# Masked cross-attention with residual, then top-2 mixture-of-experts feed-forward layer

A Trainium2 kernel in raw Bass, and a series of changes to it. Each change is traced through the code, then its result is given.

The first phase runs layer norm, masked cross-attention, output projection and top-2 routing per sequence, and places token rows into per-expert regions of `lists`. After `A.close()` the second phase loops over `NTILE` tiles of 256 rows: SP loads rows, weights and bias, PE transposes rows and runs both matrix products, ScalarE applies Gelu and copies high parts, and VectorE computes low parts and adds the bias. Rows, raw weights and split weights alternate between two buffers, and bias rows rotate over three in `b2_in`. Each `Step` wraps one semaphore and its issued count; `need` makes an engine wait for a count, by default all that has been issued so far, and emits nothing when that count was already waited for. At the end GpSimd gathers two result rows per token and VectorE adds them, weighted by the gates, to `x2`.

## The inputs

The reference program's inputs, by name, type and shape:

~~~text
x: float32 [8, 256, 256]
ctx_1024: float32 [8, 256, 256]
mask_BxS2_bf1: bool [8, 256]
mask_BxSxS2_bf1: bool [8, 256, 256]
L0_xattn_Wq: float32 [256, 256]
L0_xattn_Wk: float32 [256, 256]
L0_xattn_Wv: float32 [256, 256]
L0_xattn_Wo: float32 [256, 256]
L0_xattn_bo: float32 [256]
L0_ffn_w_gate: float32 [8, 256]
L0_ffn_W1: float32 [8, 256, 1024]
L0_ffn_b1: float32 [8, 1024]
L0_ffn_W2: float32 [8, 1024, 256]
L0_ffn_b2: float32 [8, 256]
~~~

## The kernel

This version passes the check below. Parts that the changes do not touch are left out, as marked.

~~~python
from contextlib import ExitStack
import numpy as np
import concourse.bass as bass
from concourse import mybir
F32 = mybir.dt.float32
F32R = mybir.dt.float32r
BF16 = mybir.dt.bfloat16
U8 = mybir.dt.uint8
I32 = mybir.dt.int32
I16 = mybir.dt.int16
ALU = mybir.AluOpType
ACT = mybir.ActivationFunctionType
AX = mybir.AxisListType
P = 128
LN_EPS = 1e-5
BIG = 2.0 ** 100
FAR = 2.0 ** 17
class Step:
    def __init__(self, ctx, nc, name, by=1):
        self.sem, self.by, self.count, self.waited = ctx.enter_context(nc.semaphore(name)), by, 0, {}
    def did(self, instruction):
        instruction.then_inc(self.sem, self.by)
        self.count += self.by
def need(engine, step, count=None):
    count = step.count if count is None else count
    if count > step.waited.get(engine, 0):
        engine.wait_ge(step.sem, count)
        step.waited[engine] = count
class Queue:
    def __init__(self, engine):
        self.engine, self.kept = engine, []
    def _keep(self, call, args, kwargs):
        entry = Entry(call, args, kwargs)
        self.kept.append(entry)
        return entry
    def matmul(self, *args, **kwargs):
        return self._keep(self.engine.matmul, args, kwargs)
    def transpose(self, *args, **kwargs):
        return self._keep(self.engine.transpose, args, kwargs)
    def wait_ge(self, *args):
        return self._keep(self.engine.wait_ge, args, {})
    def write(self, masked):
        for entry in self.kept:
            kwargs = dict(entry.kwargs)
            unmasked = kwargs.pop("unmasked", {})
            if not masked:
                if unmasked is None:
                    continue
                kwargs.update(unmasked)
            instruction = entry.call(*entry.args, **kwargs)
            for sem, by in entry.raised:
                instruction.then_inc(sem, by)
class Entry:
    def __init__(self, call, args, kwargs):
        self.call, self.args, self.kwargs, self.raised = call, args, kwargs, []
    def then_inc(self, sem, by):
        self.raised.append((sem, by))
def build(nc, x, ctxT, pad, pad_c_in, mask, maskT, WqT_in, WkT_in, WvT_in, WoT_in, bo, wgT_in, W1, b1T_in, W2, b2, out):
    pe, dve, act, pool, sp = nc.tensor, nc.vector, nc.scalar, nc.gpsimd, nc.sync
    NB, L, E = x.shape
    NE, _, F = W1.shape
    D = 16
    H = E // D
    TT = L // P
    KC = E // P
    NT = NB * TT
    HALF = 4 * D
    MQ = H * HALF // P
    MF = F // P
    OQ = 4
    OS = P // OQ
    SCALE = 1.0 / float(np.sqrt(D))
    TS = 256
    TOP = 2
    REGION = NT * P + TS
    EXTRA = (TOP * NT * P - NE) // TS
    NTILE = NE + EXTRA
    MORE = NT * P // TS - 1
    assert TT == 2 and KC == 2 and H == 16 and MQ == 8
    x_d = x.rearrange("n (t p) e -> n p t e", p=P)
    c_d = ctxT.rearrange("n (k p) l -> n p k l", p=P)
# ... lines 82 to 84 left out
    lists = nc.dram_tensor("lists", [NE * REGION, E], F32, kind="Internal").ap()
    results = nc.dram_tensor("results", [NTILE * TS, E], F32, kind="Internal").ap()
    top = ExitStack()
    with top:
        def step(name, by=1):
            return Step(top, nc, name, by)
        def sb(ctx, name, shape, dt=F32):
            return ctx.enter_context(nc.sbuf_tensor(name, shape, dt))
        ident = sb(top, "ident", [P, P])
        x2 = sb(top, "x2", [P, NT, E])
        b1T = sb(top, "b1T", [P, NE * MF])
        less = sb(top, "less", [P, NE, NE])
        base = sb(top, "base", [P, NE])
# ... lines 98 to 103 left out
        w1_in = [sb(top, "w1_in0", [P, KC, F])]
        w2_in = [sb(top, "w2_in0", [P, MF, E])]
        A = ExitStack()
        bank = [A.enter_context(nc.psum_tensor(f"bank{i}", [P, 512], F32)) for i in range(8)]
        s1_bank, s2_bank, pv_bank = bank[0:2], bank[2:4], bank[4]
        MISC = (5, 6, 7)
# ... lines 110 to 135 left out
        Q = [sb(A, f"Q{i}", [P, MQ, L], F32R) for i in range(3)]
        K = [sb(A, f"K{i}", [P, MQ, L], F32R) for i in range(3)]
        V = [sb(A, f"V{i}", [P, TT, H, OS]) for i in range(3)]
# ... lines 139 to 170 left out
        ld_w.did(act.dma_start(b1T[:], b1T_in))
        ld_w.did(act.dma_start(bo_b[:], bo.rearrange("(o e) -> o e", o=1).to_broadcast([P, E])))
        ld_w.did(act.dma_start(pad_c[:], pad_c_in))
        ld_w.did(act.dma_start(pad_r[:].rearrange("p n l -> p (n l)"), pad.rearrange("(o n) l -> o (n l)", o=1)
                               .to_broadcast([P, NB * L])))
        made = {}
        def load(n):
            need(sp, dve_ln)
            need(sp, pool_ln)
            need(sp, pool_x2)
            need(sp, act_misc)
            need(sp, dve_lo)
            need(sp, act_bq)
            need(sp, dve_bk)
            ld_c[n % 2].did(sp.dma_start(cin[n % 2][:], c_d[n]))
            ld_x[n % 2].did(sp.dma_start(xin[n % 2][:], x_d[n]))
            ld_m[n % 2].did(sp.dma_start(min_[n % 2][:, 0], m_d[n]))
            ld_m[n % 2].did(sp.dma_start(min_[n % 2][:, 1], mT_d[n]))
# ... lines 189 to 223 left out
        need(dve, dve_c)
        dve_c.did(dve.tensor_scalar(sel[:], rows16[:].rearrange("p (h o) -> p h o", o=1).to_broadcast([P, H, P]),
                                    rowsm[:], None, ALU.mult))
        features = ident[:].rearrange("p (s o d) -> p s o d", o=1, d=D).to_broadcast([P, P // D, 2, D])
        for part in range(2):
            for other in range(2):
# ... lines 230 to 247 left out
        def take():
            if not turns:
                turns.append(given.pop(0))
            b = turns.pop(0)
            for stage, count in readers[b]:
                need(pe, stage, count)
            return b
        def claim():
            while not turns:
                yield
            return take()
        def give(b):
            readers[b] = ((act_misc, act_misc.count), (dve_misc, dve_misc.count))
            given.append(b)
        def parts(src, hi, lo):
            act_misc.did(act.activation(hi, src, ACT.Copy))
            need(dve, act_misc)
            dve_misc.did(dve.tensor_tensor(lo, src, hi.bitcast(F32), ALU.subtract))
# ... lines 266 to 289 left out
        OT = [[sb(A, f"OT{i}{q}", [P, L]) for q in range(H // OQ)] for i in range(2)]
# ... lines 291 to 306 left out
        def wait_made(tag):
            while tag not in made:
                yield
            for stage, count in made[tag]:
                need(pe, stage, count)
        read = {}
        def turn_rows(source, src, tag, dst):
# ... lines 314 to 327 left out
            if len(dst) == 2:
                parts(v, dst[0][:], dst[1][:])
            else:
                act_misc.did(act.activation(dst[0][:], v, ACT.Copy))
            give(b)
# ... lines 333 to 335 left out
        def split_ctx(n):
            need(act, ld_c[n % 2])
            need(act, pe_misc, read.get(("c", n - 1), 0))
            act_misc.did(act.activation(cT[0][:], cin[n % 2][:], ACT.Copy))
            need(dve, ld_c[n % 2])
            need(dve, act_misc)
            dve_lo.did(dve.tensor_tensor(cT[1][:], cin[n % 2][:], cT[0][:].bitcast(F32), ALU.subtract))
            here = ((act_misc, act_misc.count), (dve_lo, dve_lo.count))
            yield
            made["c", n] = here
        def product(o, lhs, rhs):
            terms = [(lhs[a], rhs[c], kc) for kc in range(KC) for a, c in ((0, 0), (0, 1), (1, 0))]
            for j, (l, r, kc) in enumerate(terms):
                i = pe.matmul(o, l(kc), r(kc), start=(j == 0), stop=(j == len(terms) - 1))
            return i
        def norm(n, which, src, dst, last_read):
            need(dve, pool_ln)
            for t in range(TT):
                dve_ln.did(dve.bn_stats(stats[which][:, t], src[:, t]))
            yield
            need(dve, dve_ln)
            for t in range(TT):
                dve_ln.did(dve.bn_aggr(mv[which][:, t], stats[which][:, t]))
            need(pool, dve_ln)
            pool_ln.did(pool.tensor_scalar(ve[which][:], mv[which][:, :, 1], LN_EPS, None, ALU.add))
            need(pool, pool_ln)
            pool_ln.did(pool.tensor_tensor(rstd[which][:], ve[which][:], half[:], ALU.pow))
            here = pool_ln.count
            yield
# ... lines 365 to 367 left out
            for t in range(TT):
                dve_ln.did(dve.tensor_scalar(dst[:, t], src[:, t], mv[which][:, t, 0:1], rstd[which][:, t:t + 1],
                                             ALU.subtract, ALU.mult))
            here = ((dve_ln, dve_ln.count),)
            yield
            made[("xn", "x2n")[which], n] = here
        def norm1(n):
            need(dve, ld_x[n % 2])
            need(pool, ld_x[n % 2])
            need(pool, ld_w)
            for t in range(TT):
                pool_x2.did(pool.tensor_tensor(x2[:, n * TT + t], xin[n % 2][:, t], bo_b[:], ALU.add))
            yield from norm(n, 0, xin[n % 2], xn, ("xn", n - 1))
        def masks(n):
            need(act, ld_m[n % 2])
            need(act, dve_misc, weights_done)
            need(act, pe_s1, max(n - 2, 0) * H)
            for t in range(TT):
                act_bq.did(act.activation(Bq[n % 3][:, t], min_[n % 2][:, 0, t], ACT.Identity, bias=nbig[:],
# ... lines 387 to 389 left out
            need(dve, ld_m[n % 2])
            need(dve, pe_s2, max(n - 2, 0) * H)
            dve_bk.did(dve.scalar_tensor_tensor(
                Bk[n % 3][:], min_[n % 2][:, 1], BIG, padR[:, n:n + 1].to_broadcast([P, TT, L]), ALU.mult, ALU.add))
            yield
            need(dve, act_bq, here)
            need(dve, dve_misc)
            dve_misc.did(dve.tensor_reduce(free_[:], Bq[n % 3][:], AX.X, ALU.max))
            need(dve, dve_misc)
            dve_misc.did(dve.tensor_scalar(free_[:], free_[:], 0.0, None, ALU.is_ge))
# ... lines 400 to 404 left out
            dve_misc.did(dve.tensor_tensor(nanb[:, n * TT:(n + 1) * TT], free_[:], free_[:], ALU.subtract))
        def project(n, which, w, src):
            tag = (("x", "c")[which], n)
            while tag not in made:
                yield
# ... lines 410 to 419 left out
            need(dve, pe_misc, here)
            parts(bank[b][:].rearrange("p (k l) -> p k l", k=KC), flat[which][0][:], flat[which][1][:])
            give(b)
            here = ((act_misc, act_misc.count), (dve_misc, dve_misc.count))
            yield
            made[("q", "k")[which], n] = here
        def heads_rows(n, which, pick, m0, dst):
            tag = (("q", "k")[which], n)
            while tag not in made:
                yield
            b = yield from claim()
            yield from wait_made(tag)
            for m in range(m0, m0 + 2):
                chunk, s = divmod(2 * m, P // D)
                for part in range(2):
                    i = pe.matmul(bank[b][:, (m - m0) * L:(m - m0 + 1) * L], pick[part][:, s:s + 2].rearrange(
                        "p s c d -> p (s c d)"), flat[which][part][:, chunk, :], start=(part == 0), stop=(part == 1))
            pe_misc.did(i)
            here = pe_misc.count
            yield
            need(act, pe_misc, here)
            need(act, pe_s2, max(n - 2, 0) * H)
            act_misc.did(act.activation(dst[n % 3][:, m0:m0 + 2].rearrange("p m l -> p (m l)"), bank[b][:], ACT.Copy))
            give(b)
            ready[n] = ((act_misc, act_misc.count), (act_bq, act_bq.count))
        def values(n):
# ... lines 446 to 455 left out
            need(act, pool_c)
            need(act, pe_pv, max(n - 2, 0) * H)
            act_misc.did(act.activation(V[n % 3][:, :, :, 0:D],
                                        bank[b][:].rearrange("p (t h d) -> p t h d", t=TT, d=D), ACT.Copy))
# ... lines 460 to 462 left out
        def max_rows(n):
            nm = nmax[n % 2][:].rearrange("p h (t o) -> p t o h", o=1).to_broadcast([P, TT, 2, H])
            hi, lo = mrep[:, :, :, 0, :], mrep[:, :, :, 1, :]
            need(dve, dve_max, (n + 1) * H)
# ... lines 467 to 480 left out
            need(act, pe_misc, here)
            need(act, pe_s2, max(n - 1, 0) * H)
            act_misc.did(act.activation(mT[n % 2][:], bank[b][:, 0:L], ACT.Copy))
            give(b)
            maxima[n] = act_misc.count
        def head(g):
            n, h = divmod(g, H)
            return n, h, slice((h % 2) * HALF, (h % 2 + 1) * HALF), h // 2
        def scores_for_max(g):
            n, h, r, m = head(g)
            b = s1_bank[g % 2]
            for stage, count in ready[n]:
                need(pe, stage, count)
            need(pe, dve_max, max(g - 1, 0))
            pe.matmul(b[:], identb[:], Bq[n % 3][:].rearrange("p t l -> p (t l)"), start=True, stop=False,
                      unmasked=None)
            for t in range(TT):
                i = pe.matmul(b[:, t * L:(t + 1) * L], Q[n % 3][r, m, t * P:(t + 1) * P], K[n % 3][r, m, :],
                              start=False, stop=(t == TT - 1), unmasked=dict(start=True, stop=True))
            pe_s1.did(i)
        def take_max(g):
            n, h, _, _ = head(g)
            need(dve, pe_s1, g + 1)
            if h == 0:
                need(dve, dve_misc)
            dve_max.did(dve.tensor_reduce(nmax[n % 2][:, h, :], s1_bank[g % 2][:].rearrange("p (t k) -> p t k", t=TT),
                                          AX.X, ALU.max, negate=True))
        def scores(g):
            n, h, r, m = head(g)
            b = s2_bank[g % 2]
            need(pe, act_exp, max(g - 1, 0))
            need(pe, act_misc, maxima[n])
            need(pe, dve_bk, n + 1)
# ... lines 514 to 522 left out
        def exponentials(g):
            need(act, pe_s2, g + 1)
            need(act, pe_pv, max(g - 2, 0))
            act_exp.did(act.activation(prob[g % 3][:].rearrange("p t l -> p (t l)"), s2_bank[g % 2][:], ACT.Exp,
                                       scale=SCALE))
# ... lines 528 to 540 left out
        def copy_out(g):
            n, h, _, _ = head(g)
            need(dve, pe_pv, g + 1)
            need(dve, pe_misc, read.get(("OT", n - 2), 0))
            dve_ot.did(dve.tensor_copy(OT[n % 2][h // OQ][:], pv_bank[:, 0:L]))
        def divide(n, t):
# ... lines 547 to 562 left out
            dve_misc.did(dve.tensor_tensor(ao[:, t].rearrange("p (h d) -> p h d", d=D), v[:, :, 0:D],
                                           rden[:].rearrange("p (h o) -> p h o", o=1).to_broadcast([P, H, D]),
                                           ALU.mult))
            give(b)
# ... lines 567 to 592 left out
        def route(n):
# ... lines 594 to 605 left out
            raw = bank[b][:, 0:TT * NE].rearrange("p (t e) -> p t e", e=NE)
            dve_misc.did(dve.tensor_reduce(mx[:], raw, AX.X, ALU.max))
            def over(v):
                return v.rearrange("p (t o) -> p t o", o=1).to_broadcast([P, TT, NE])
            need(dve, dve_misc)
            need(dve, dve_gate)
# ... lines 612 to 624 left out
            need(dve, dve_gate)
            dve_gate.did(dve.tensor_scalar(gate[:], lg[:], 0.0, None, ALU.max))
            need(dve, dve_gate)
            shape = [P, TT, NE, NE]
            gj = gate[:].rearrange("p t (o e) -> p t o e", o=1).to_broadcast(shape)
            gi = gate[:].rearrange("p t (e o) -> p t e o", o=1).to_broadcast(shape)
            dve_gate.did(dve.tensor_tensor(larger[:], gj, gi, ALU.is_gt))
            dve_gate.did(dve.tensor_tensor(equal[:], gj, gi, ALU.is_equal))
            need(dve, dve_gate)
            dve_gate.did(dve.tensor_tensor(equal[:], equal[:], less[:].rearrange("p (o e) j -> p o e j", o=1)
                                           .to_broadcast(shape), ALU.mult))
            need(dve, dve_gate)
            dve_gate.did(dve.tensor_tensor(larger[:], larger[:], equal[:], ALU.add))
# ... lines 638 to 640 left out
            T = slice(n * TT, (n + 1) * TT)
# ... lines 642 to 659 left out
            dve_misc.did(dve.tensor_tensor(place[:, T], bank[b][:, 0:TT * NE].rearrange("p (t e) -> p t e", e=NE),
                                           base[:].rearrange("p (o e) -> p o e", o=1).to_broadcast([P, TT, NE]),
                                           ALU.add))
            give(b)
# ... lines 664 to 673 left out
            need(dve, dve_gate)
            dve_gate.did(dve.tensor_reduce(ends[:, 1], off[:], AX.X, ALU.max))
            need(dve, dve_gate)
            need(dve, st_list[n % 2])
# ... lines 678 to 693 left out
        def at(g, piece):
            starts.setdefault(g, []).append(piece)
# ... lines 696 to 716 left out
            at(g1 + 11, lambda n=n: turn_rows(("x2n", n), x2n[n % 2], ("y", n), [yT]))
            at(g1 + 13, lambda n=n: route(n))
        NG = NB * H
        going = []
        for g in range(min(starts), max(starts) + 2 * H):
            turns += given
            given.clear()
            if 0 <= g < NG:
                scores_for_max(g)
            if 0 <= g - LAG2 < NG:
                scores(g - LAG2)
            if 0 <= g - LAGV < NG:
                weighted(g - LAGV)
            if 0 <= g < NG:
                take_max(g)
            if 0 <= g - LAG2 < NG:
                exponentials(g - LAG2)
            if 0 <= g - LAGV < NG and (g - LAGV) % OQ == OQ - 1:
                copy_out(g - LAGV)
            going = [p for p in going if next(p, "end") != "end"]
            for piece in starts.get(g, []):
                p = piece()
                if next(p, "end") != "end":
                    going.append(p)
        assert not going
        with nc.tensor.If(hidden_keys):
            pe.write(masked=True)
        with nc.tensor.Else():
            pe.write(masked=False)
        pe = nc.tensor
        A.close()
        for engine in (sp, act, dve, pe, pool):
            for stage in (act_bq, dve_bk, dve_lo, pe_misc, dve_misc, act_misc, pe_pv, pe_s2, act_exp, dve_ln, dve_gate, dve_ot, pool_ln,
                          pool_x2):
                need(engine, stage)
        w1_in.append(sb(top, "w1_in1", [P, KC, F]))
        w2_in.append(sb(top, "w2_in1", [P, MF, E]))
        W1p = [[sb(top, f"W1p{i}{q}", [P, KC, F], F32R) for q in range(2)] for i in range(2)]
        W2p = [[sb(top, f"W2p{i}{q}", [P, MF, E], F32R) for q in range(2)] for i in range(2)]
        b2_in = [sb(top, f"b2_in{i}", [P, E]) for i in range(3)]
        b1c = [sb(top, f"b1c{i}", [P, MF]) for i in range(2)]
        xg = [sb(top, f"xg{i}", [P, TS // P, E]) for i in range(2)]
        xgT = [[sb(top, f"xgT{i}{q}", [P, KC, TS], F32R) for q in range(2)] for i in range(2)]
        hf = [sb(top, f"hf{i}", [P, 2, TS]) for i in range(2)]
        hp = [[sb(top, f"hp{i}{q}", [P, MF, TS], F32R) for q in range(2)] for i in range(2)]
        y = [sb(top, f"y{i}", [P, TS // P, E]) for i in range(2)]
        x_bank = [top.enter_context(nc.psum_tensor("x_bank", [P, 512], F32))]
        h_bank = [top.enter_context(nc.psum_tensor(f"h_bank{i}", [P, 2, TS], F32)) for i in range(4)]
        y_bank = [top.enter_context(nc.psum_tensor(f"y_bank{i}", [P, TS // P, E], F32)) for i in range(2)]
        n_bank = top.enter_context(nc.psum_tensor("n_bank", [P, NE], F32))
        count = sb(top, "count", [P, NE])
        steps = sb(top, "steps", [P, NE, MORE])
        extra = sb(top, "extra", [P, NE])
        prod = sb(top, "prod", [P, NE, NE])
        pre = sb(top, "pre", [P, NE])
        upto = sb(top, "upto", [P, NE])
        last = sb(top, "last", [P, 1])
        number = sb(top, "number", [P, EXTRA])
        over_ = sb(top, "over_", [P, EXTRA, NE])
        past = sb(top, "past", [P, EXTRA, NE])
        tile_e = sb(top, "tile_e", [P, EXTRA])
        tile_s = sb(top, "tile_s", [P, EXTRA])
        table = sb(top, "table", [P, 2, EXTRA], I32)
        zrow = sb(top, "zrow", [P, NE], I32)
        place_ = sb(top, "place_", [P, NT, NE])
        beyond = sb(top, "beyond", [P, NT, NE])
        shift = sb(top, "shift", [P, 2, NE])
        low = sb(top, "low", [P, NT])
        is_k = sb(top, "is_k", [P, 2, NT, NE])
        picked = sb(top, "picked", [P, NT, NE])
        found = sb(top, "found", [P, 2, NT])
        gates = sb(top, "gates", [P, 2, NT])
        index = sb(top, "index", [P, 2, NT], I32)
        dve_r, pool_r, pe_r = step("dve_r"), step("pool_r"), step("pe_r")
        ld_xg = [step(f"ld_xg{i}", 16) for i in range(2)]
        ld_b2 = [step(f"ld_b2{i}", 16) for i in range(3)]
        act_w, dve_w1, dve_w2 = step("act_w"), step("dve_w1"), step("dve_w2")
        pe_xg, act_xg, dve_xg = step("pe_xg"), step("act_xg"), step("dve_xg")
        pe_h, act_h, dve_h = step("pe_h"), step("act_h"), step("dve_h")
        pe_y, dve_y = step("pe_y"), step("dve_y")
        dve_b1, act_b1, act_hi = step("dve_b1"), step("act_b1"), step("act_hi")
        st_y = step("st_y", 16)
        ld_r = [step(f"ld_r{i}", 16) for i in range(4)]
        dve_o = step("dve_o")
        st_out = step("st_out", 16)
        for k in range(MORE):
            pool_r.did(pool.memset(steps[:, :, k:k + 1], float(TS * (k + 1))))
        for k in range(EXTRA):
            pool_r.did(pool.memset(number[:, k:k + 1], float(k)))
        def tables():
            def row(v, shape):
                return v.rearrange("p (o e) -> p o e", o=1).to_broadcast(shape)
            def col(v, shape):
                return v.rearrange("p (e o) -> p e o", o=1).to_broadcast(shape)
            pe_r.did(pe.matmul(n_bank[:], onesb[:], run[:], start=True, stop=True))
            need(dve, pe_r)
            need(dve, pool_r)
            dve_r.did(dve.tensor_copy(count[:], n_bank[:]))
            yield
            need(dve, dve_r)
            dve_r.did(dve.tensor_tensor(zrow[:], count[:], base[:], ALU.add))
            yield
            need(dve, dve_r)
            dve_r.did(dve.tensor_tensor(steps[:], col(count[:], [P, NE, MORE]), steps[:], ALU.is_gt))
            yield
            need(dve, dve_r)
            dve_r.did(dve.tensor_reduce(extra[:], steps[:], AX.X, ALU.add))
            yield
            need(dve, dve_r)
            dve_r.did(dve.tensor_tensor(prod[:], row(extra[:], [P, NE, NE]), less[:], ALU.mult))
            yield
            need(dve, dve_r)
            dve_r.did(dve.tensor_reduce(pre[:], prod[:], AX.X, ALU.add))
            yield
            need(dve, dve_r)
# ... lines 832 to 865 left out
            table_done.append(dve_r.count)
            bt = base[:].rearrange("p (o e) -> p o e", o=1).to_broadcast([P, NT, NE])
            dve_r.did(dve.tensor_tensor(place_[:], place[:], bt, ALU.subtract))
            yield
# ... lines 870 to 894 left out
            need(dve, dve_r)
            dve_r.did(dve.tensor_reduce(low[:], beyond[:], AX.X, ALU.min))
            yield
            need(dve, dve_r)
            dve_r.did(dve.tensor_tensor(is_k[:, 0], beyond[:], col(low[:], wide), ALU.is_equal))
            yield
            need(dve, dve_r)
            dve_r.did(dve.tensor_tensor(is_k[:, 1], chosen[:], is_k[:, 0], ALU.subtract))
            yield
            need(dve, dve_r)
            for k in range(TOP):
                dve_r.did(dve.tensor_tensor(picked[:], is_k[:, k], place_[:], ALU.mult))
                yield
                need(dve, dve_r)
                dve_r.did(dve.tensor_reduce(found[:, k], picked[:], AX.X, ALU.add))
                yield
                need(dve, dve_r)
                dve_r.did(dve.tensor_copy(index[:, k], found[:, k]))
                yield
                need(dve, dve_r)
                dve_r.did(dve.tensor_tensor(picked[:], is_k[:, k], weight[:], ALU.mult))
                yield
                need(dve, dve_r)
                dve_r.did(dve.tensor_reduce(gates[:, k], picked[:], AX.X, ALU.add))
                yield
                need(dve, dve_r)
        W1_d = W1.rearrange("e (k p) f -> e p k f", p=P)
        W2_d = W2.rearrange("e (m p) d -> e p m d", p=P)
        b2_d = b2.rearrange("(o e) d -> o e d", o=1)
        where = {}
        def load_weights(i):
            k = i % 2
            if i < NE:
                w1, w2, bb = W1_d[i], W2_d[i], b2_d[:, i, :]
            else:
                e = where[i][1]
                w1, w2 = (w[bass.ds(e, 1)].rearrange("o p a b -> (o p) a b") for w in (W1_d, W2_d))
                bb = b2_d[:, bass.ds(e, 1), :].rearrange("o u d -> o (u d)")
            if i > 1:
                need(sp, dve_w1)
            ld_w1[k].did(sp.dma_start(w1_in[k][:], w1))
            if i > 1:
                need(sp, dve_w2)
            ld_w2[k].did(sp.dma_start(w2_in[k][:], w2))
            need(sp, dve_y)
            ld_b2[i % 3].did(sp.dma_start(b2_in[i % 3][:], bb.to_broadcast([P, E])))
        def load_rows(i):
            k = i % 2
            if i >= NE:
                need(sp, dve_r, table_done[0])
                where[i] = (sp.value_load(table[0:1, 0, i - NE:i - NE + 1], min_val=0, max_val=NE * REGION - TS),
                            sp.value_load(table[0:1, 1, i - NE:i - NE + 1], min_val=0, max_val=NE - 1))
            if i == 0:
                need(sp, st_list[0])
                need(sp, st_list[1])
                need(sp, st_zero)
                ld_b2[0].did(sp.dma_start(b2_in[0][:], b2_d[:, 0, :].to_broadcast([P, E])))
            if i == NE:
                need(sp, ld_xg[0])
                need(sp, ld_xg[1])
                for e in range(NE):
                    z = sp.value_load(zrow[0:1, e:e + 1], min_val=e * REGION, max_val=e * REGION + REGION - TS)
                    st_zero.did(sp.dma_start(lists[bass.ds(z, TS), :].rearrange("(t p) e -> p t e", p=P), zero[:]))
                need(sp, st_zero)
            rows_ = lists[i * REGION:i * REGION + TS, :] if i < NE else lists[bass.ds(where[i][0], TS), :]
            need(sp, pe_xg)
            ld_xg[k].did(sp.dma_start(xg[k][:], rows_.rearrange("(t p) e -> p t e", p=P)))
        def split(i, which, part):
            src, dst, ld, stage, reader = ((w1_in, W1p, ld_w1, dve_w1, pe_h), (w2_in, W2p, ld_w2, dve_w2, pe_y))[which]
            k = i % 2
            n = src[k].shape[1] // 2
            c = slice(part * n, (part + 1) * n)
            need(act, ld[k])
            need(act, reader)
            act_w.did(act.activation(dst[k][0][:, c], src[k][:, c], ACT.Copy))
            yield
            need(dve, ld[k])
            need(dve, reader)
            need(dve, act_w)
            stage.did(dve.tensor_tensor(dst[k][1][:, c], src[k][:, c], dst[k][0][:, c].bitcast(F32), ALU.subtract))
        def turn_tile(i):
            k = i % 2
            need(pe, ld_xg[k])
            need(pe, dve_xg)
            for kc in range(KC):
                for t in range(TS // P):
                    ins = pe.transpose(x_bank[0][:, kc * TS + t * P:kc * TS + (t + 1) * P],
                                       xg[k][:, t, kc * P:(kc + 1) * P], ident[:])
            pe_xg.did(ins)
            need(act, pe_xg)
            need(act, pe_h)
            v = x_bank[0][:].rearrange("p (k l) -> p k l", k=KC)
            act_xg.did(act.activation(xgT[k][0][:], v, ACT.Copy))
            need(dve, act_xg)
            dve_xg.did(dve.tensor_tensor(xgT[k][1][:], v, xgT[k][0][:].bitcast(F32), ALU.subtract))
        def bias1(i):
            if i < NE:
                return b1T[:, i * MF:(i + 1) * MF]
            e = dve.value_load(table[0:1, 1, i - NE:i - NE + 1], min_val=0, max_val=NE - 1)
            need(dve, act_h)
            need(dve, act_b1)
            dve_b1.did(dve.tensor_copy(b1c[i % 2][:], b1T[:, bass.ds(e * MF, MF)]))
            return b1c[i % 2][:]
        def hidden(i, pair):
            k = i % 2
            b = h_bank[pair]
            need(pe, act_h, max(act_h.count - 6, 0))
            if pair == 0:
                need(pe, dve_w1)
                need(pe, dve_xg)
            for u in range(2):
                m = 2 * pair + u
                terms = [(kc, a, c) for kc in range(KC) for a, c in ((0, 0), (0, 1), (1, 0))]
                for j, (kc, a, c) in enumerate(terms):
                    ins = pe.matmul(b[:, u, :], W1p[k][a][:, kc, m * P:(m + 1) * P], xgT[k][c][:, kc, :],
                                    start=(j == 0), stop=(j == len(terms) - 1))
            pe_h.did(ins)
        def gelu(i, pair, bias):
            need(act, pe_h, i * (MF // 2) + pair + 1)
            need(act, dve_h, max(dve_h.count - 1, 0))
            need(act, act_hi, max(act_hi.count - 1, 0))
            need(act, dve_b1)
            for u in range(2):
                m = 2 * pair + u
                act_h.did(act.activation(hf[pair % 2][:, u], h_bank[pair][:, u], ACT.Gelu, bias=bias[:, m:m + 1]))
        def hidden_parts(i, pair):
            k = i % 2
            c = slice(2 * pair, 2 * pair + 2)
            need(act, act_h)
            need(act, pe_y)
            act_hi.did(act.activation(hp[k][0][:, c], hf[pair % 2][:], ACT.Copy))
            need(dve, act_hi)
            dve_h.did(dve.tensor_tensor(hp[k][1][:, c], hf[pair % 2][:], hp[k][0][:, c].bitcast(F32), ALU.subtract))
        def outputs(i, t):
            k = i % 2
            need(pe, dve_h, h_done[i])
            need(pe, dve_w2, 2 * (i + 1))
            need(pe, dve_y)
            terms = [(m, a, c) for m in range(MF) for a, c in ((0, 0), (0, 1), (1, 0))]
            for j, (m, a, c) in enumerate(terms):
                ins = pe.matmul(y_bank[k][:, t, :], hp[k][a][:, m, t * P:(t + 1) * P], W2p[k][c][:, m, :],
                                start=(j == 0), stop=(j == len(terms) - 1))
            if t == TS // P - 1:
                pe_y.did(ins)
        def store(i):
            k = i % 2
            need(dve, pe_y, i + 1)
            need(dve, ld_b2[i % 3])
            need(dve, st_y)
            for t in range(TS // P):
                dve_y.did(dve.tensor_tensor(y[k][:, t], y_bank[k][:, t], b2_in[i % 3][:], ALU.add))
            need(act, dve_y)
            st_y.did(act.dma_start(results[i * TS:(i + 1) * TS, :].rearrange("(t p) e -> p t e", p=P), y[k][:]))
        h_done = {}
        table_done = []
        load_weights(1)
        load_rows(0)
        load_rows(1)
        for j, which in ((0, 0), (0, 1), (1, 0)):
            for part in range(2):
                for _ in split(j, which, part):
                    pass
        need(act, pe_misc)
        act_b1.did(act.activation(b1c[0][:, 0:1], b1T[:, 0:1], ACT.Gelu))
        turn_tile(0)
        working = tables()
        for i in range(NTILE + 1):
            if i < NTILE:
                bias = bias1(i)
                for pair in range(MF // 2):
                    hidden(i, pair)
                    gelu(i, pair, bias)
                    which, j = (1, i) if pair < 2 else (0, i + 1)
                    s = split(j, which, pair % 2) if 0 < i and j < NTILE else iter(())
                    hidden_parts(i, pair)
                    next(s, None)
                    next(s, None)
                    for _ in range(2):
                        next(working, None)
                h_done[i] = dve_h.count
            if i + 1 < NTILE:
                turn_tile(i + 1)
            if i:
                for t in range(TS // P):
                    outputs(i - 1, t)
                store(i - 1)
            if i + 2 < NTILE:
                load_rows(i + 2)
                load_weights(i + 2)
        got = [[sb(top, f"got{k}{j}", [P, E]) for j in range(4)] for k in range(TOP)]
        need(pool, st_y)
        need(pool, dve_r)
        def gather(T):
            need(pool, dve_o)
            for k in range(TOP):
                ld_r[T % 4].did(pool.indirect_dma_start(
                    out=got[k][T % 4][:], out_offset=None, in_=results,
                    in_offset=bass.IndirectOffsetOnAxis(ap=index[:, k, T:T + 1], axis=0)))
        for T in range(3):
            gather(T)
        for T in range(NT):
            if T + 3 < NT:
                gather(T + 3)
            need(dve, ld_r[T % 4])
            for k in range(TOP):
                need(dve, dve_o)
                dve_o.did(dve.scalar_tensor_tensor(x2[:, T], got[k][T % 4][:], gates[:, k, T:T + 1], x2[:, T],
                                                   ALU.mult, ALU.add))
            if T % 4 == 3:
                need(sp, dve_o)
                st_out.did(sp.dma_start(out_d[:, T - 3:T + 1], x2[:, T - 3:T + 1]))
        need(sp, st_out)
def kernel(x, ctx_1024, mask_BxS2_bf1, mask_BxSxS2_bf1, L0_xattn_Wq, L0_xattn_Wk, L0_xattn_Wv, L0_xattn_Wo,
           L0_xattn_bo, L0_ffn_w_gate, L0_ffn_W1, L0_ffn_b1, L0_ffn_W2, L0_ffn_b2):
    import concourse.bacc as bacc
    from concourse.bass_utils import run_bass_kernel_spmd
    tokens, p = mask_BxS2_bf1.size, P
    named = dict(x=x, ctxT=ctx_1024.transpose(0, 2, 1), pad=mask_BxS2_bf1,
                 pad_c_in=mask_BxS2_bf1.reshape(tokens // p, p).T, mask=mask_BxSxS2_bf1,
                 maskT=mask_BxSxS2_bf1.transpose(0, 2, 1), WqT_in=L0_xattn_Wq.T, WkT_in=L0_xattn_Wk.T,
                 WvT_in=L0_xattn_Wv.T, WoT_in=L0_xattn_Wo.T, bo=L0_xattn_bo, wgT_in=L0_ffn_w_gate.T, W1=L0_ffn_W1,
                 b1T_in=L0_ffn_b1.reshape(-1, p).T, W2=L0_ffn_W2, b2=L0_ffn_b2)
    nc = bacc.Bacc("TRN2", target_bir_lowering=False, num_devices=1)
    arrays, args = {}, {}
    for name, a in named.items():
        a = np.ascontiguousarray(a)
        if a.dtype == bool:
            a = a.view(np.uint8)
        arrays[f"in_{name}"] = a
        args[name] = nc.dram_tensor(f"in_{name}", a.shape, mybir.dt.from_np(a.dtype), kind="ExternalInput").ap()
    out = nc.dram_tensor("out_0", np.shape(x), F32, kind="ExternalOutput").ap()
# ... lines 1126 to 1129 left out
~~~

## The check

Each version is built for the chip and then run in the instruction-level simulator with its race detector on. The run must end, and the outputs must be finite and agree with the reference within bounds. A version can fail by a data race (a PSUM bank conflict among them), a semaphore race, a deadlock, NaN or inf, wrong values, a read of memory that it has not written, or a refusal by the build. The simulator fills memory that was never written with NaN and refuses most reads of bytes that still belong to an earlier tile.

## Change 1, to the kernel above

This one passes the check and is taken as given; a later change starts from it.

~~~diff
--- before.py
+++ after.py
@@ -789,7 +789,7 @@
         index = sb(top, "index", [P, 2, NT], I32)
         dve_r, pool_r, pe_r = step("dve_r"), step("pool_r"), step("pe_r")
         ld_xg = [step(f"ld_xg{i}", 16) for i in range(2)]
-        ld_b2 = [step(f"ld_b2{i}", 16) for i in range(3)]
+        ld_b2 = [step(f"ld_b2{i}", 16) for i in range(4)]
         act_w, dve_w1, dve_w2 = step("act_w"), step("dve_w1"), step("dve_w2")
         pe_xg, act_xg, dve_xg = step("pe_xg"), step("act_xg"), step("dve_xg")
         pe_h, act_h, dve_h = step("pe_h"), step("act_h"), step("dve_h")
~~~

## Change 2, to the kernel above

~~~diff
--- before.py
+++ after.py
@@ -931,10 +931,10 @@
                 w1, w2 = (w[bass.ds(e, 1)].rearrange("o p a b -> (o p) a b") for w in (W1_d, W2_d))
                 bb = b2_d[:, bass.ds(e, 1), :].rearrange("o u d -> o (u d)")
             if i > 1:
-                need(sp, dve_w1)
+                need(sp, dve_w1, 2 * (i - 1))
             ld_w1[k].did(sp.dma_start(w1_in[k][:], w1))
             if i > 1:
-                need(sp, dve_w2)
+                need(sp, dve_w2, 2 * (i - 1))
             ld_w2[k].did(sp.dma_start(w2_in[k][:], w2))
             need(sp, dve_y)
             ld_b2[i % 3].did(sp.dma_start(b2_in[i % 3][:], bb.to_broadcast([P, E])))
@@ -1064,23 +1064,24 @@
                 for pair in range(MF // 2):
                     hidden(i, pair)
                     gelu(i, pair, bias)
-                    which, j = (1, i) if pair < 2 else (0, i + 1)
+                    which, j = (0, i + 1) if pair < 2 else (1, i)
                     s = split(j, which, pair % 2) if 0 < i and j < NTILE else iter(())
                     hidden_parts(i, pair)
                     next(s, None)
                     next(s, None)
                     for _ in range(2):
                         next(working, None)
+                    if pair == 1 and i + 1 < NTILE:
+                        turn_tile(i + 1)
+                    if pair == 2 and i + 2 < NTILE:
+                        load_rows(i + 2)
+                    if pair == 3 and i + 2 < NTILE:
+                        load_weights(i + 2)
                 h_done[i] = dve_h.count
-            if i + 1 < NTILE:
-                turn_tile(i + 1)
             if i:
                 for t in range(TS // P):
                     outputs(i - 1, t)
                 store(i - 1)
-            if i + 2 < NTILE:
-                load_rows(i + 2)
-                load_weights(i + 2)
         got = [[sb(top, f"got{k}{j}", [P, E]) for j in range(4)] for k in range(TOP)]
         need(pool, st_y)
         need(pool, dve_r)
~~~

The change moves `turn_tile`, `load_rows` and `load_weights` inside the pair loop, swaps the order of the splits, and gives the `dve_w1` and `dve_w2` waits explicit counts. Two things are to be checked: whether `2 * (i - 1)` covers the last splits reading `w1_in[k]` and `w2_in[k]`, and whether `store(i - 1)` has read its `b2_in` buffer before `load_weights(i + 2)` refills it.

`split` raises `dve_w1` or `dve_w2` once per part, two per tile counted from tile 0. Tile `i` reuses the staging buffer of tile `i - 2`, whose second part brings the count to `2 * (i - 1)`. Each subtraction first waits `need(dve, act_w)`, so the scalar copy of that part has also read. At pair 3 of iteration `i` the last part of `w2_in` for tile `i` is already issued, so `load_weights(i + 2)` waits for a count that is reached. This place holds.

`store(i - 1)` follows the pair loop, while `load_weights(i + 2)` now runs inside it, and `(i + 2) % 3` equals `(i - 1) % 3`. In iteration 1, `load_weights(3)` meets a `dve_y` count of 0, so `need(sp, dve_y)` emits no wait, and the DMA puts tile 3's bias into `b2_in[0]`. `store(0)` comes next and waits for `ld_b2[0]` at 32, tile 0's load and tile 3's. It therefore adds tile 3's bias to tile 0's rows. Each later iteration with `i + 2 < NTILE` does likewise, so `results` is finite and wrong.

Verdict: it gives wrong values.

Result: the version gave wrong values.

~~~text
output 0 (8, 256, 256): relative error 6.321e-02 (under 2e-2 is asked for); farthest at (0, 5, 252): 0.7950311899185181 for 0.25146615505218506
~~~

## Change 3, on top of change 1

~~~diff
--- before.py
+++ after.py
@@ -753,7 +753,7 @@
         w2_in.append(sb(top, "w2_in1", [P, MF, E]))
         W1p = [[sb(top, f"W1p{i}{q}", [P, KC, F], F32R) for q in range(2)] for i in range(2)]
         W2p = [[sb(top, f"W2p{i}{q}", [P, MF, E], F32R) for q in range(2)] for i in range(2)]
-        b2_in = [sb(top, f"b2_in{i}", [P, E]) for i in range(3)]
+        b2_in = [sb(top, f"b2_in{i}", [P, E]) for i in range(4)]
         b1c = [sb(top, f"b1c{i}", [P, MF]) for i in range(2)]
         xg = [sb(top, f"xg{i}", [P, TS // P, E]) for i in range(2)]
         xgT = [[sb(top, f"xgT{i}{q}", [P, KC, TS], F32R) for q in range(2)] for i in range(2)]
@@ -931,13 +931,13 @@
                 w1, w2 = (w[bass.ds(e, 1)].rearrange("o p a b -> (o p) a b") for w in (W1_d, W2_d))
                 bb = b2_d[:, bass.ds(e, 1), :].rearrange("o u d -> o (u d)")
             if i > 1:
-                need(sp, dve_w1)
+                need(sp, dve_w1, 2 * (i - 1))
             ld_w1[k].did(sp.dma_start(w1_in[k][:], w1))
             if i > 1:
-                need(sp, dve_w2)
+                need(sp, dve_w2, 2 * (i - 1))
             ld_w2[k].did(sp.dma_start(w2_in[k][:], w2))
             need(sp, dve_y)
-            ld_b2[i % 3].did(sp.dma_start(b2_in[i % 3][:], bb.to_broadcast([P, E])))
+            ld_b2[i % 4].did(sp.dma_start(b2_in[i % 4][:], bb.to_broadcast([P, E])))
         def load_rows(i):
             k = i % 2
             if i >= NE:
@@ -964,12 +964,13 @@
             k = i % 2
             n = src[k].shape[1] // 2
             c = slice(part * n, (part + 1) * n)
+            read_ = (MF // 2, 1)[which] * max(i - 1, 0)
             need(act, ld[k])
-            need(act, reader)
+            need(act, reader, read_)
             act_w.did(act.activation(dst[k][0][:, c], src[k][:, c], ACT.Copy))
             yield
             need(dve, ld[k])
-            need(dve, reader)
+            need(dve, reader, read_)
             need(dve, act_w)
             stage.did(dve.tensor_tensor(dst[k][1][:, c], src[k][:, c], dst[k][0][:, c].bitcast(F32), ALU.subtract))
         def turn_tile(i):
@@ -1039,10 +1040,10 @@
         def store(i):
             k = i % 2
             need(dve, pe_y, i + 1)
-            need(dve, ld_b2[i % 3])
+            need(dve, ld_b2[i % 4])
             need(dve, st_y)
             for t in range(TS // P):
-                dve_y.did(dve.tensor_tensor(y[k][:, t], y_bank[k][:, t], b2_in[i % 3][:], ALU.add))
+                dve_y.did(dve.tensor_tensor(y[k][:, t], y_bank[k][:, t], b2_in[i % 4][:], ALU.add))
             need(act, dve_y)
             st_y.did(act.dma_start(results[i * TS:(i + 1) * TS, :].rearrange("(t p) e -> p t e", p=P), y[k][:]))
         h_done = {}
@@ -1064,23 +1065,24 @@
                 for pair in range(MF // 2):
                     hidden(i, pair)
                     gelu(i, pair, bias)
-                    which, j = (1, i) if pair < 2 else (0, i + 1)
+                    which, j = (0, i + 1) if pair < 2 else (1, i)
                     s = split(j, which, pair % 2) if 0 < i and j < NTILE else iter(())
                     hidden_parts(i, pair)
                     next(s, None)
                     next(s, None)
                     for _ in range(2):
                         next(working, None)
+                    if pair == 1 and i + 1 < NTILE:
+                        turn_tile(i + 1)
+                    if pair == 2 and i + 2 < NTILE:
+                        load_rows(i + 2)
+                    if pair == 3 and i + 2 < NTILE:
+                        load_weights(i + 2)
                 h_done[i] = dve_h.count
-            if i + 1 < NTILE:
-                turn_tile(i + 1)
             if i:
                 for t in range(TS // P):
                     outputs(i - 1, t)
                 store(i - 1)
-            if i + 2 < NTILE:
-                load_rows(i + 2)
-                load_weights(i + 2)
         got = [[sb(top, f"got{k}{j}", [P, E]) for j in range(4)] for k in range(TOP)]
         need(pool, st_y)
         need(pool, dve_r)
~~~

The change moves the next tiles' transposes and loads into the pair loop, swaps the split order, counts several waits explicitly, and rotates `b2_in` over four buffers. Two things are to be checked: whether the `dve_y` wait covers the last `store` reading `b2_in[i % 4]` before its refill, and whether `read_` in `split` covers every matmul that reads the old `W1p[k]` or `W2p[k]`.

In iteration `i`, `load_weights(i + 2)` runs at pair 3 and fills `b2_in[(i + 2) % 4]`, which held tile `i - 2`. `store(i - 2)` was issued at the end of iteration `i - 1`, so `need(sp, dve_y)` asks for `2 * (i - 1)`, both its additions. `store(i - 1)` reads residue `(i - 1) % 4`, next refilled by tile `i + 3` one iteration later. `ld_b2` already has four semaphores in the version it starts from.

In `split`, tile `i` overwrites tile `i - 2`. `hidden` raises `pe_h` once per pair, reaching `MF // 2 * (i - 1)` after tile `i - 2`; `outputs` raises `pe_y` once per tile, reaching `i - 1`. The Trainium skill's TensorE page says matmuls complete in program order, so `read_` covers every reader. Tiles 0 and 1 overwrite nothing.

The staging waits `2 * (i - 1)` count two parts per tile through tile `i - 2`, all issued before pair 3's load. `load_rows(i + 2)` waits on `pe_xg` for all issued transposes, tile `i`'s among them. `turn_tile(i + 1)` still waits in full for `ld_xg`, `dve_xg` and `pe_h`, and writes the `xgT` buffers that `hidden` of tile `i - 1` read.

Verdict: it passes the check.

Result: the version passed the check.

## Change 4, on top of change 3

~~~diff
--- before.py
+++ after.py
@@ -970,7 +970,7 @@
             act_w.did(act.activation(dst[k][0][:, c], src[k][:, c], ACT.Copy))
             yield
             need(dve, ld[k])
-            need(dve, reader, read_)
+            need(dve, reader)
             need(dve, act_w)
             stage.did(dve.tensor_tensor(dst[k][1][:, c], src[k][:, c], dst[k][0][:, c].bitcast(F32), ALU.subtract))
         def turn_tile(i):
~~~

In `split`, the vector engine's wait on `reader` goes from the count `read_` to everything issued so far, while the scalar engine's wait keeps `read_`. Two things are to be checked: whether all work counted in `pe_h` or `pe_y` at that point can finish without later vector instructions, and whether the wait still covers the matmuls that read the old `dst[k][1]`.

At pairs 0 and 1 of iteration `i`, `split` treats `W1p` for tile `i + 1`. The `pe_h` count issued by then ends with `hidden(i, pair)`, which is `i * (MF // 2) + pair + 1`. The vector instruction of `hidden_parts(i, pair)` was issued just before; it waits on `act_hi`, whose copy waits on `act_h`, whose Gelu waits on that same `pe_h` count. The vector engine has thus already passed that point. `hidden(i, pair)` itself needs `dve_w1`, `dve_xg` and `act_h` only at counts issued earlier, so no circle forms. At pairs 2 and 3 the reader is `pe_y`, last raised by `outputs(i - 2)` to `i - 1`, and `read_` for tile `i` is also `i - 1`: the same wait.

The old `W1p[k][1]` belongs to tile `i - 1`, whose last pair brings `pe_h` to `i * (MF // 2)`, which is `read_`. The new count exceeds it by `pair + 1`, so those matmuls are covered. The scalar write to `dst[k][0]` keeps `read_`, which covers the same matmuls. Before the loop both counts are 0 and nothing is overwritten.

Verdict: it passes the check.

Result: the version passed the check.

## Change 5, to the kernel above

~~~diff
--- before.py
+++ after.py
@@ -1078,9 +1078,6 @@
                 for t in range(TS // P):
                     outputs(i - 1, t)
                 store(i - 1)
-            if i + 2 < NTILE:
-                load_rows(i + 2)
-                load_weights(i + 2)
         got = [[sb(top, f"got{k}{j}", [P, E]) for j in range(4)] for k in range(TOP)]
         need(pool, st_y)
         need(pool, dve_r)
~~~

The change removes the calls of `load_rows(i + 2)` and `load_weights(i + 2)` from the end of the tile loop. Two things are to be checked: whether the waits on `ld_xg`, `ld_w1`, `ld_w2` and `ld_b2` stand for a load of the tile being processed, and whether `xg`, `w1_in`, `w2_in` and `b2_in` hold tile `i`'s data for every `i` from 2 on.

With the loop's calls gone, the remaining loads are `load_weights(1)`, `load_rows(0)` and `load_rows(1)`, besides tile 0's weights. `need` uses the count issued so far. For tile 2, the waits on `ld_xg[0]`, `ld_w1[0]` and `ld_w2[0]` stand for tile 0's loads. `ld_b2[2]` was never raised, so its count is 0, and `need(dve, ld_b2[2])` compares 0 with 0 and emits no wait.

`turn_tile(2)` and the splits of tile 2 read `xg[0]`, `w1_in[0]` and `w2_in[0]`, which hold tile 0's data: written bytes, but the wrong tile. Bias is different. `load_rows(0)` fills `b2_in[0]`, `load_weights(1)` fills `b2_in[1]`, and `b2_in[2]` gets no DMA. `b2_in` is allocated after `A.close()`, in space that first-phase tensors gave back. In iteration 3, `store(2)` adds `b2_in[2]` to `y_bank[0]`, reading bytes that this tensor never wrote and that still belong to an earlier one. The stale rows and weights would give wrong values, but those are compared only after the run ends, and this read is refused during it.

Verdict: it reads memory that it has not written, or goes out of bounds.

Result: the version read memory that it had not written, or went out of bounds.

~~~text
RuntimeError: Attempt to read data for sbuf tensor b2_in2 (id: 135) accessed memory that's potentially conflicting with
  - K0 (line 92, 
~~~

## Change 6, on top of change 3

~~~diff
--- before.py
+++ after.py
@@ -1040,10 +1040,10 @@
         def store(i):
             k = i % 2
             need(dve, pe_y, i + 1)
-            need(dve, ld_b2[i % 4])
+            need(dve, ld_b2[i % 3])
             need(dve, st_y)
             for t in range(TS // P):
-                dve_y.did(dve.tensor_tensor(y[k][:, t], y_bank[k][:, t], b2_in[i % 4][:], ALU.add))
+                dve_y.did(dve.tensor_tensor(y[k][:, t], y_bank[k][:, t], b2_in[i % 3][:], ALU.add))
             need(act, dve_y)
             st_y.did(act.dma_start(results[i * TS:(i + 1) * TS, :].rearrange("(t p) e -> p t e", p=P), y[k][:]))
         h_done = {}
~~~

In `store`, the wait on `ld_b2` and the read of `b2_in` are indexed by `i % 3`, while `load_weights` keeps `i % 4`. Two things are to be checked: whether `b2_in[i % 3]` holds tile `i`'s bias when `store(i)` adds it, and whether the `dve_y` wait in `load_weights` covers the last `store` that reads the buffer being refilled.

`load_weights` puts tile `j`'s bias into `b2_in[j % 4]`, and iteration `i` issues the load of tile `i + 2` at pair 3, before `store(i - 1)`. `store(0)`, `store(1)` and `store(2)` read buffers 0, 1 and 2, which still hold tiles 0, 1 and 2, since tiles 4, 5 and 6 are loaded in iterations 2, 3 and 4, each after the matching store. `store(3)` is issued in iteration 4 and reads `b2_in[3 % 3]`, buffer 0. Tile 4's load went there in iteration 2. The wait on `ld_b2[0]` asks for 32, so tile 4's bias has landed, and tile 3's rows receive it. `store(4)` reads buffer 1, which by then holds tile 5's bias.

`need(sp, dve_y)` in `load_weights` takes every addition issued so far, whichever buffer it read, so no earlier reader is overtaken. Each later `store` waits on the semaphore with the same index as its buffer, at full count. Reads and refills are ordered and every byte read is written. The fault is in the values: from tile 3 on, `results` carries another tile's bias wherever `i % 3` and `i % 4` differ.

Verdict: it gives wrong values.

Result: the version gave wrong values.

~~~text
output 0 (8, 256, 256): relative error 5.189e-02 (under 2e-2 is asked for); farthest at (0, 4, 22): -0.8903066515922546 for -1.4675921201705933
~~~

## Change 7, on top of change 3

~~~diff
--- before.py
+++ after.py
@@ -931,13 +931,13 @@
                 w1, w2 = (w[bass.ds(e, 1)].rearrange("o p a b -> (o p) a b") for w in (W1_d, W2_d))
                 bb = b2_d[:, bass.ds(e, 1), :].rearrange("o u d -> o (u d)")
             if i > 1:
-                need(sp, dve_w1, 2 * (i - 1))
+                need(sp, dve_w1)
             ld_w1[k].did(sp.dma_start(w1_in[k][:], w1))
             if i > 1:
-                need(sp, dve_w2, 2 * (i - 1))
+                need(sp, dve_w2)
             ld_w2[k].did(sp.dma_start(w2_in[k][:], w2))
             need(sp, dve_y)
-            ld_b2[i % 4].did(sp.dma_start(b2_in[i % 4][:], bb.to_broadcast([P, E])))
+            ld_b2[i % 3].did(sp.dma_start(b2_in[i % 3][:], bb.to_broadcast([P, E])))
         def load_rows(i):
             k = i % 2
             if i >= NE:
~~~

In `load_weights`, the waits on `dve_w1` and `dve_w2` take the full issued counts, and the bias load is indexed by `i % 3` while `store` keeps `i % 4`. Two things are to be checked: whether every split in those counts can finish without the load that waits on it, and whether `b2_in[i % 4]` holds tile `i`'s bias when `store(i)` reads it.

At pair 3 of iteration `i`, when `load_weights(i + 2)` is called, `dve_w1` counts the splits through tile `i + 1` and `dve_w2` those through tile `i`. Those splits are already issued, and they wait on `ld_w1` and `ld_w2` for tiles up to `i + 1`, loaded in earlier iterations or before the loop. None needs the load of tile `i + 2`, so SP's wait completes. This place holds.

The bias loads now fill `b2_in[0]` in `load_rows(0)` and `b2_in[i % 3]` in `load_weights`: buffers 0, 1 and 2. `store` reads `b2_in[i % 4]`. In iteration 4, `store(3)` takes `ld_b2[3]`, whose count is 0, so `need` emits no wait, and the addition reads `b2_in[3]`. No DMA ever filled that tensor; it lies in space given back by `A.close()`, and the read is refused.

A second fault stands earlier: in iteration 1, `load_weights(3)` refills `b2_in[0]` before `store(0)`, which adds tile 3's bias. Those bytes are written, so it would show only in the final comparison, and the refused read stops the run before that.

Verdict: it reads memory that it has not written, or goes out of bounds.

Result: the version read memory that it had not written, or went out of bounds.

~~~text
RuntimeError: Attempt to read data for sbuf tensor b2_in3 (id: 136) accessed memory that's potentially conflicting with
  - K0 (line 92, 
~~~
